# A change to a kernel

A Trainium2 kernel in raw Bass. Each change is traced through the code before it is run; then its result is given, and at the end why.

## The inputs

From the reference program:

~~~python
kernel_name = 'mk_metaformer_d1_conv_nchw512_r2_04bee0'
_drawn_inputs = setup_inputs
def setup_inputs(seed: int=0):
    np.random.seed(seed)
    _w = jnp.asarray
    def _rec_inputs():
        import jax
        import jax.numpy as jnp
        _gk = jax.random.key(seed)
        x = 1.508e-05 + 1 * jax.random.normal(jax.random.fold_in(_gk, 1), (8, 256, 64, 64), jnp.float32)
        return x
    x = _rec_inputs()
    def _L0_conv_setup():
        import jax, jax.numpy as jnp
        import numpy as np
        CHANNELS = [256, 128, 64, 32]
        key = jax.random.key(seed)
        x = jax.random.normal(key, (8, 256, 64, 64), dtype=jnp.float32)
        return {'x': x, 'ind': 0}
    _L0_conv_all = _L0_conv_setup()
    _L0_conv_in = {k: v for k, v in _L0_conv_all.items() if k in ()}
    del _L0_conv_all
    def _L0_ffn_setup():
        import jax, jax.numpy as jnp
        import numpy as np
        MARK_AX, OP_ADD, OP_SUB = (0, 1, 2)
        ALU_LO, ALU_HI = (16, 32)
        AX_CARRY_LO, AX_CARRY_HI = (48, 32)
        OPCODE_BASE = 40
        OUTPUT_LO, OUTPUT_HI, CARRY = (64, 72, 80)
        NIB_A, NIB_B, OP_START = (0, 1, 10)
        RESULT, CARRY_OUT = (50, 101)
        GE_POS, GE_DIM = (8, 80)
        OPC_ADD, OPC_SUB = (25, 26)
        B, S, D = (8, 2048, 256)
        def _decode_nibble(x, base):
            return jnp.argmax(x[..., base:base + 16] > 0.5, axis=-1).astype(x.dtype)
        def _pipeline(h, W, b):
            for i in range(3):
                h = jnp.einsum('bspd,od->bspo', h, W[i]) + b[i]
                if i < 2:
                    h = jax.nn.relu(h)
            return h
        key = jax.random.key(seed)
        kx, k1, k2, k3, k4 = jax.random.split(key, 5)
        x_bd = jax.random.uniform(kx, (B, S, D), dtype=jnp.float32)
        Wa = jax.random.normal(k1, (3, GE_DIM, GE_DIM), dtype=jnp.float32) * 0.05
        ba = jax.random.normal(k2, (3, GE_DIM), dtype=jnp.float32) * 0.05
        Ws = jax.random.normal(k3, (3, GE_DIM, GE_DIM), dtype=jnp.float32) * 0.05
        bs = jax.random.normal(k4, (3, GE_DIM), dtype=jnp.float32) * 0.05
        return {'x_bd': x_bd, 'Wa': Wa, 'ba': ba, 'Ws': Ws, 'bs': bs}
    _L0_ffn_all = _L0_ffn_setup()
    _L0_ffn_in = {k: v for k, v in _L0_ffn_all.items() if k in ('Wa', 'ba', 'Ws', 'bs')}
    del _L0_ffn_all
    return {'x': x, 'L0_ffn_Wa': _L0_ffn_in['Wa'], 'L0_ffn_ba': _L0_ffn_in['ba'], 'L0_ffn_Ws': _L0_ffn_in['Ws'], 'L0_ffn_bs': _L0_ffn_in['bs']}
def setup_inputs(seed=0):
    import zlib
    import numpy as np
    out = dict(_drawn_inputs(seed))
    spreads = {}
    factors = {}
    for name, (base, spread) in spreads.items():
        noise = np.random.default_rng([zlib.crc32(name.encode()), seed]).standard_normal(out[name].shape)
        drawn = base * np.exp(spread * noise) if base else spread * noise
        out[name] = jnp.asarray(drawn.astype(out[name].dtype))
    for name, factor in factors.items():
        out[name] = (out[name] * factor).astype(out[name].dtype)
    return out
~~~

## The kernel

This version passes the check below.

~~~python
from contextlib import ExitStack
import concourse.bass as bass
from concourse import mybir
F32 = mybir.dt.float32
F32R = mybir.dt.float32r
F16 = mybir.dt.float16
BF16 = mybir.dt.bfloat16
ALU = mybir.AluOpType
ACT = mybir.ActivationFunctionType
B, C, H, W = 8, 256, 64, 64
P = 128
D = 80
IMGS = P // H
PAIRS = B // IMGS
CW = 8
CHUNKS = W // CW
NCHUNK = PAIRS * CHUNKS
HALF = CW // 2
RING = 16
GROUPS = CW // 2
QC = 4
LATE = 1
EARLY = [q for q in range(QC) if q != LATE]
FIRST_PARTS = (0, W // 4, W // 2)
LAST_PARTS = (0, W // 4, W // 2, 3 * W // 4, W)
ALU_LO, ALU_HI, AX_LO, OP_COL, OUT_LO, OUT_HI, CARRY = 16, 32, 48, 65, 64, 72, 80
NIB = 16
UC = OP_COL + 2
OP_ADD_F = 35
RESULT = 50
CARRY_F = D - 1
MAIN = P - D
REM = D - MAIN
NV = 11
V_LO, V_HI, V_ONE = 6, 8, 10
PARTS = 3
ROWS = 2 * PARTS * NV
SCALE = 2048.0
MAGIC = 1.5 * 2.0 ** 23
K_ID, K_BAND, K_RANK, K_IOTA, K_ISA, K_ISS, K_T80, K_T81, K_EPS = 0, 128, 256, 304, 320, 321, 322, 323, 324
K_N = K_EPS + 2 * CW
B_CONV, B_L1M, B_L1R, B_L2, B_FT, B_Y, B_YT = 0, 2, 3, 4, 5, 6, 7
LAST_STEP = NCHUNK + 6
class Chain:
    def __init__(self, eng, sem, per):
        self.eng, self.sem, self.per, self.n = eng, sem, per, 0
    def turn(self, i, n=0):
        self.base, self.n = i * self.per, n
    def count(self, ins):
        ins.then_inc(self.sem, 1)
        self.n += 1
    def wait(self):
        wait(self.eng, self.sem, self.base + self.n)
    def end(self):
        assert self.n == self.per, (self.n, self.per)
def known(i):
    return isinstance(i, int)
def wait(eng, sem, value):
    if not known(value) or value > 0:
        eng.wait_ge(sem, value)
def chunk_at(t, j, pair, lag):
    c = t - lag
    if known(c) and not 0 <= c < NCHUNK:
        return None
    behind = 1 if lag > j else 0
    return c, (j - lag) % CHUNKS, (pair + behind) % 2
def tile_at(t, j, s, lag):
    behind = (lag - s + GROUPS - 1) // GROUPS
    c = t - 4 - behind
    if known(c) and not 0 <= c < NCHUNK:
        return None
    s = (s - lag) % GROUPS
    return GROUPS * c + s, s, c, (j - 4 - behind) % CHUNKS
def run_steps(eng, step):
    for t in range(CHUNKS):
        step(t, t, 0)
    with eng.Fori(1, PAIRS) as pair:
        for j in range(CHUNKS):
            with eng.register(f"pair_{eng.engine.name}_{j}") as copy:
                eng.reg_mov(copy, pair)
                here = eng.snap(copy, min_val=1, max_val=PAIRS - 1)
                step(here * CHUNKS + j, j, here)
    for t in range(NCHUNK, LAST_STEP):
        step(t, t % CHUNKS, t // CHUNKS)
def build(nc, x_d, wa_d, ba_d, ws_d, bs_d, cst_d, out_d):
    with ExitStack() as ctx:
        def sb(name, shape, dt):
            return ctx.enter_context(nc.sbuf_tensor(name, shape, dt))
        def sem(name):
            return ctx.enter_context(nc.semaphore(name))
        xbuf = sb("xbuf", [P, 2 * C * W], F32)
        n32 = sb("n32", [P, 2, HALF, C], F32)
        nhi = sb("nhi", [P, RING, C], F16)
        nlo = sb("nlo", [P, RING, C], F16)
        cst = sb("consts", [P, K_N], F32)
        band = sb("band", [P, P], F16)
        identb = sb("identb", [P, P], BF16)
        stat = sb("stat", [P, 2 * CW, 6], F32)
        s_sum = sb("s_sum", [P, 2 * CW], F32)
        s_dif = sb("s_dif", [P, 2 * CW], F32)
        s_m2 = sb("s_m2", [P, 2 * CW], F32)
        s_dd = sb("s_dd", [P, 2 * CW], F32)
        s_var = sb("s_var", [P, 2, 2 * CW], F32)
        s_sqrt = sb("s_sqrt", [P, 2, 2 * CW], F32)
        s_r0 = sb("s_r0", [P, 2 * CW], F32)
        s_nt = sb("s_nt", [P, 2 * CW], F32)
        s_nu = sb("s_nu", [P, 2 * CW], F32)
        mean = sb("mean", [P, 4, 2 * CW], F32)
        rstd = sb("rstd", [P, 4, 2 * CW], F32)
        rn = sb("rn", [P, 4, CW], F32)
        gain = sb("gain", [P, 4, CW], F32)
        shift = sb("shift", [P, 4, CW], F32)
        ut = sb("ut", [P, CW, UC], F32)
        u = sb("u", [P, CW, UC], F32)
        g = sb("g", [P, CW, 3 * NIB], F32)
        gw = sb("gw", [P, CW, 3, NIB], F32)
        mx1 = sb("mx1", [P, CW, 3], F32)
        nfree = sb("nfree", [P, CW, 3], F32)
        nhit = sb("nhit", [P, CW, 3], F32)
        marks = sb("marks", [P, CW, 3], F32)
        noadd = sb("noadd", [P, CW], F32)
        subraw = sb("subraw", [P, CW], F32)
        xres = sb("xres", [P, CW, 2], F32)
        msk = sb("msk", [P, 4, 3, CW], F32)
        val = sb("val", [P, CW, NV], BF16)
        feat = sb("feat", [P, 2, CW, P], BF16)
        featT = sb("featT", [P, 2, 2, 4 * P], BF16)
        h1m = sb("h1m", [P, 2, 512], F32)
        h1r = sb("h1r", [P, 2, 512], F32R)
        h2 = sb("h2", [P, 2 * GROUPS, 512], F32)
        ysb = sb("ysb", [P, 512], F32)
        ya = sb("ya", [P, CW, 2, 2], F32)
        ys = sb("ys", [P, CW, 2, 2], F32)
        yy = sb("yy", [P, CW, 2, 2], F32)
        yc = sb("yc", [P, CW, 2], F32)
        yr = sb("yr", [P, CW, 2], F32)
        yrr = sb("yrr", [P, CW, 2], F32)
        ycar = sb("ycar", [P, CW], F32)
        ycar2 = sb("ycar2", [P, CW], F32)
        hot = sb("hot", [P, CW, 2, NIB], F32)
        raw = h2[:, :, :].rearrange("p b n -> p (b n)")
        nat = raw[:, 0:2 * D].rearrange("p (k d) -> p k d", k=2)
        nat2, nat2r, nat3 = (raw[:, (2 + k) * P:(3 + k) * P] for k in range(3))
        tl = raw[:, 5 * P:5 * P + 5 * P // 2].bitcast(BF16) \
            .rearrange("p (k n) -> p k n", k=5)
        natb = sb("natb", [P, 2], F32)
        b2 = sb("b2", [P, 2], F32)
        base, res, res2 = (raw[:, k * P:k * P + 3 * NV].rearrange("p (k v) -> p k v", k=3) for k in (8, 9, 10))
        part = sb("part", [P, 3, PARTS, NV], BF16)
        w1 = sb("w1", [P, 5, P], BF16)
        w2m = sb("w2m", [P, P], F32)
        w2r = sb("w2r", [P, P], F32R)
        w3 = sb("w3", [P, 32], F32)
        ps = ctx.enter_context(nc.psum_tensor("ps", [P, 8, 512], F32))
        ftp = ps[:, B_FT, :].bitcast(BF16)
        ytv = ps[:, B_YT, :].rearrange("p (b m o) -> p b m o", b=CW, m=2)
        cst_loaded = sem("cst_loaded")
        w_loaded = sem("w_loaded")
        zeroed = sem("zeroed")
        band_ready = sem("band_ready")
        setup_v = sem("setup_v")
        setup_pe = sem("setup_pe")
        first_loaded = [sem(f"first_loaded{i}") for i in range(len(FIRST_PARTS) - 1)]
        x_loaded = sem("x_loaded")
        stored = [sem(f"stored{q}") for q in range(QC)]
        last_stored = sem("last_stored")
        ln = sem("ln")
        var_ready = sem("var_ready")
        sqrt_ready = sem("sqrt_ready")
        fin_ready = sem("fin_ready")
        n_ready = sem("n_ready")
        hi_ready = sem("hi_ready")
        lo_ready = sem("lo_ready")
        conv_done = sem("conv_done")
        x1_done = sem("x1_done")
        u_read = sem("u_read")
        dec = sem("dec")
        rank_ready = sem("rank_ready")
        top_ready = sem("top_ready")
        feat_ready = sem("feat_ready")
        ft_done = sem("ft_done")
        ft_copied = sem("ft_copied")
        l1m_done = sem("l1m_done")
        l1r_done = sem("l1r_done")
        h1m_ready = sem("h1m_ready")
        h1hi_ready = sem("h1hi_ready")
        h1lo_ready = sem("h1lo_ready")
        l2_done = sem("l2_done")
        h2_ready = sem("h2_ready")
        l3_done = sem("l3_done")
        y_copied = sem("y_copied")
        yt_done = sem("yt_done")
        y_read = sem("y_read")
        out_ready = sem("out_ready")
        hotc = sem("hotc")
        def xview(parity):
            lo = parity * (C * W)
            return xbuf[:, bass.ds(lo, C * W)].rearrange("p (c w) -> p w c", w=W)
        def over(ap, shape):
            return ap.broadcast_to(shape)
        block = ctx.enter_context(nc.Block())
        @block.sync
        def _(sp):
            def tile_part(parity, img, q):
                n = C // QC * W
                return xbuf[img * H:(img + 1) * H, bass.ds(parity * (C * W) + q * n, n)] \
                    .rearrange("p (c w) -> p c w", w=W)
            def dram_part(ap, pair, img, q):
                cs = slice(q * (C // QC), (q + 1) * (C // QC))
                return ap[bass.ds(pair * IMGS + img, 1), cs].rearrange("b c h w -> (b h) c w")
            def load(pair, parity, q):
                for img in range(IMGS):
                    sp.dma_start(tile_part(parity, img, q), dram_part(x_d, pair, img, q)).then_inc(x_loaded, 16)
            def store(pair, q):
                for img in range(IMGS):
                    sp.dma_start(dram_part(out_d, pair, img, q), tile_part(pair % 2, img, q)) \
                        .then_inc(stored[q], 16)
            def columns(parity, img, c0, c1, w0, w1):
                return xbuf[img * H:(img + 1) * H, bass.ds(parity * (C * W) + c0 * W, (c1 - c0) * W)] \
                    .rearrange("p (c w) -> p c w", w=W)[:, :, w0:w1]
            def image(ap, b, c0, c1, w0, w1):
                return ap[b:b + 1, c0:c1, :, w0:w1].rearrange("b c h w -> (b h) c w")
            def load_weights():
                sp.wait_ge(zeroed, 1)
                loads = [
                    (nat[0:D, 0, :], wa_d[0]), (nat[D:P, 0, :], ws_d[0, 0:MAIN]),
                    (nat2[0:D, 0:D], wa_d[1]), (nat2[0:D, D:P], ws_d[1, :, 0:MAIN]),
                    (natb[0:D, 0:1], ba_d[0].unsqueeze(1)), (natb[D:P, 0:1], bs_d[0, 0:MAIN].unsqueeze(1)),
                    (b2[0:D, 0:1], ba_d[1].unsqueeze(1)), (b2[0:D, 1:2], bs_d[1].unsqueeze(1)),
                ]
                for q in range(4):
                    rows = slice(REM * q, REM * (q + 1))
                    loads += [(nat[rows, 1, :], ws_d[0, MAIN:D]), (nat2r[0:D, rows], ws_d[1, :, MAIN:D]),
                              (natb[rows, 1:2], bs_d[0, MAIN:D].unsqueeze(1))]
                for i, (w_d, b_d, f) in enumerate(((wa_d, ba_d, RESULT), (wa_d, ba_d, CARRY_F),
                                                   (ws_d, bs_d, RESULT), (ws_d, bs_d, CARRY_F))):
                    at = D + i // 2
                    loads += [(nat3[i:i + 1, 0:D], w_d[2, f:f + 1]), (nat3[i:i + 1, at:at + 1], b_d[2:3, f:f + 1])]
                assert len(loads) == W_DMAS
                for dst, src in loads:
                    sp.dma_start(dst, src).then_inc(w_loaded, 16)
            per_pair = 16 * IMGS * QC
            sp.dma_start(cst[:, :], cst_d).then_inc(cst_loaded, 16)
            for i, (w0, w1) in enumerate(zip(FIRST_PARTS, FIRST_PARTS[1:])):
                for img in range(IMGS):
                    sp.dma_start(columns(0, img, 0, C, w0, w1), image(x_d, img, 0, C, w0, w1)) \
                        .then_inc(first_loaded[i], 16)
                if i == 0:
                    load_weights()
            for q in range(QC):
                for img in range(IMGS):
                    part = q * C // QC, (q + 1) * C // QC, FIRST_PARTS[-1], W
                    sp.dma_start(columns(0, img, *part), image(x_d, img, *part)).then_inc(x_loaded, 16)
            sp.wait_ge(x_loaded, per_pair)
            for q in range(QC):
                load(1, 1, q)
            def leave(pair):
                sp.wait_ge(out_ready, (pair + 1) * CHUNKS)
                for q in EARLY:
                    store(pair, q)
            def leave_late(pair):
                sp.wait_ge(hotc, (pair + 1) * (CHUNKS * HOT_STEPS))
                store(pair, LATE)
            def enter(pair, q):
                sp.wait_ge(stored[q], 16 * IMGS * (pair + 1))
                load(pair + 2, pair % 2, q)
            with sp.Fori(0, PAIRS - 2) as pair:
                sp.wait_ge(x_loaded, per_pair * (pair + 2))
                leave(pair)
                for q in EARLY:
                    enter(pair, q)
                leave_late(pair)
                enter(pair, LATE)
            leave(PAIRS - 2)
            leave_late(PAIRS - 2)
            pair, left = PAIRS - 1, 0
            late = (LATE * C // QC, (LATE + 1) * C // QC)
            for w0, w1 in zip(LAST_PARTS, LAST_PARTS[1:]):
                chunks = pair * CHUNKS + w1 // CW
                for c0, c1 in ((0, late[0]), (late[1], C), late):
                    if (c0, c1) != late:
                        sp.wait_ge(out_ready, chunks)
                    else:
                        sp.wait_ge(hotc, chunks * HOT_STEPS)
                    for img in range(IMGS):
                        b = pair * IMGS + img
                        sp.dma_start(image(out_d, b, c0, c1, w0, w1),
                                     columns(pair % 2, img, c0, c1, w0, w1)).then_inc(last_stored, 16)
                        left += 16
            for q in range(QC):
                sp.wait_ge(stored[q], 16 * IMGS * (PAIRS - 1))
            sp.wait_ge(last_stored, left)
        @block.vector
        def _(v):
            v.memset(nat2[:, :], 0.0)
            v.memset(nat2r[:, :], 0.0)
            v.memset(nat3[:, :], 0.0)
            v.memset(b2[:, :], 0.0)
            v.memset(base[:, :, :], 0.0).then_inc(zeroed, 1)
            v.memset(tl[:, :, :], 0.0)
            v.memset(feat[:, :, :, :], 0.0)
            v.memset(stat[:, :, :], 0.0)
            v.memset(val[:, :, V_ONE:V_ONE + 1], 1.0).then_inc(zeroed, 1)
            n_setup = [0]
            def done(ins):
                n_setup[0] += 1
                ins.then_inc(setup_v, 1)
                v.wait_ge(setup_v, n_setup[0])
            v.wait_ge(zeroed, 2)
            v.wait_ge(cst_loaded, 16)
            v.tensor_copy(identb[:, :], cst[:, K_ID:K_ID + P])
            v.tensor_copy(band[:, :], cst[:, K_BAND:K_BAND + P]).then_inc(band_ready, 1)
            def setup_parts():
                v.wait_ge(w_loaded, W_DMAS * 16)
                for k in range(2):
                    for j in range(PARTS):
                        v.tensor_copy(base[:, k, 2 * j:2 * j + 2], nat[:, k, OP_ADD_F:OP_ADD_F + 2])
                    for at in (V_LO, V_HI):
                        v.tensor_copy(base[:, k, at:at + 2], nat[:, k, 0:2])
                    v.tensor_copy(base[:, k, V_ONE:V_ONE + 1], natb[:, k:k + 1])
                done(v.tensor_copy(base[:, 2, 0:2], b2[:, :]))
                done(v.tensor_copy(part[:, :, 0, :], base[:, :, :]))
                done(v.tensor_tensor(res[:, :, :], base[:, :, :], part[:, :, 0, :], ALU.subtract))
                done(v.tensor_copy(part[:, :, 1, :], res[:, :, :]))
                done(v.tensor_tensor(res2[:, :, :], res[:, :, :], part[:, :, 1, :], ALU.subtract))
                done(v.tensor_copy(part[:, :, 2, :], res2[:, :, :]))
                flat = part[:, :, :, :].rearrange("p k j v -> p k (j v)")
                half = PARTS * NV
                for pos in range(2):
                    v.tensor_scalar(tl[:, pos, 0:half], flat[:, 0, :], cst[:, K_ISA:K_ISA + 1], None, ALU.mult)
                    v.tensor_scalar(tl[:, pos, half:2 * half], flat[:, 0, :], cst[:, K_ISS:K_ISS + 1], None, ALU.mult)
                    v.tensor_copy(tl[:, 2 + pos, half:2 * half], flat[:, 1, :])
                for m in range(2):
                    for j in range(PARTS):
                        at = (m * PARTS + j) * NV + V_ONE
                        if j == 0:
                            one = K_T80 if m == 0 else K_T81
                            ins = v.tensor_tensor(tl[:, 4, at:at + 1], part[:, 2, j, m:m + 1], cst[:, one:one + 1],
                                                  ALU.add)
                        else:
                            ins = v.tensor_copy(tl[:, 4, at:at + 1], part[:, 2, j, m:m + 1])
                done(ins)
                for k in range(4):
                    at = V_HI if k % 2 == 0 else V_LO
                    rows = tl[:, k, 0:ROWS].rearrange("p (r v) -> p r v", v=NV)
                    ins = v.memset(rows[:, :, at:at + 2], 0.0)
                done(ins)
            def setup_weights():
                v.wait_ge(setup_pe, 1)
                v.tensor_copy(w1[:, :, :], ftp[:, 0:5 * P].rearrange("p (k n) -> p k n", k=5))
                wt = ps[:, B_YT, :].rearrange("p (k n) -> p k n", k=4)
                v.tensor_copy(w2m[:, :], wt[:, 0, :])
                v.tensor_copy(w3[:, :], wt[:, 2, 0:32])
                done(v.tensor_copy(w2r[:, :], wt[:, 1, :]))
                for q in (1, 3):
                    rows = slice(32 * q, 32 * q + 32)
                    ins = v.tensor_tensor(w2r[rows, :], wt[rows, 1, :], w2r[rows, :], ALU.subtract)
                done(ins)
                assert n_setup[0] == SETUP_V
            lnc = Chain(v, ln, LN_STEPS)
            hc = Chain(v, hotc, HOT_STEPS)
            four = [P, CW, 2, 2]
            hot_shape = [P, CW, 2, NIB]
            def variance(i, t, j):
                lnc.wait()
                if i == 0:
                    wait(v, out_ready, t - 5)
                    v.tensor_tensor(s_sum[:, :], stat[:, :, 1], stat[:, :, 4], ALU.add)
                    v.tensor_tensor(s_dif[:, :], stat[:, :, 1], stat[:, :, 4], ALU.subtract)
                    lnc.count(v.tensor_tensor(s_m2[:, :], stat[:, :, 2], stat[:, :, 5], ALU.add))
                elif i == 1:
                    v.tensor_scalar(mean[:, j % 4, :], s_sum[:, :], 0.5, None, ALU.mult)
                    v.scalar_tensor_tensor(s_dd[:, :], s_dif[:, :], 0.25, s_dif[:, :], ALU.mult, ALU.mult)
                    lnc.count(v.scalar_tensor_tensor(s_m2[:, :], s_m2[:, :], 1.0 / C,
                                                     cst[:, K_EPS:K_EPS + 2 * CW], ALU.mult, ALU.add))
                else:
                    lnc.count(v.tensor_tensor(s_var[:, j % 2, :], s_m2[:, :], s_dd[:, :], ALU.add))
            def sigma(i, t, j):
                k, b = (j - 1) % 4, (j - 1) % 2
                if i == 0:
                    lnc.turn(t - 1, AGG_STEPS)
                    v.wait_ge(sqrt_ready, t)
                    lnc.count(v.reciprocal(s_r0[:, :], s_sqrt[:, b, :]))
                    return
                lnc.wait()
                if i == 1:
                    lnc.count(v.scalar_tensor_tensor(s_nt[:, :], s_r0[:, :], -0.5, s_r0[:, :], ALU.mult, ALU.mult))
                elif i == 2:
                    lnc.count(v.tensor_tensor(s_nu[:, :], s_nt[:, :], s_var[:, b, :], ALU.mult))
                elif i == 3:
                    lnc.count(v.scalar_tensor_tensor(rstd[:, k, :], s_nu[:, :], 1.5, s_r0[:, :], ALU.add, ALU.mult))
                    lnc.end()
                else:
                    v.tensor_scalar(rn[:, k, :], rstd[:, k, 0:CW], SCALE / 9.0, None, ALU.mult)
                    v.tensor_scalar(gain[:, k, :], rstd[:, k, CW:], 1.0, None, ALU.add)
                    v.scalar_tensor_tensor(shift[:, k, :], mean[:, k, CW:], -1.0, rstd[:, k, CW:],
                                           ALU.mult, ALU.mult).then_inc(fin_ready, 1)
            def result(i, last, k):
                c, jc, par = last
                cols = xview(par)[:, jc * CW:(jc + 1) * CW, :]
                add, sub, act = (msk[:, k, n, :] for n in range(3))
                if i == 0:
                    hc.turn(c)
                    hc.wait()
                    v.wait_ge(feat_ready, c + 1)
                    v.wait_ge(yt_done, c + 1)
                    v.tensor_tensor(ya[:, :, :, :], ytv[:, :, :, 0:2],
                                    over(add.unsqueeze(2).unsqueeze(3), four), ALU.mult)
                    v.tensor_tensor(ys[:, :, :, :], ytv[:, :, :, 2:4],
                                    over(sub.unsqueeze(2).unsqueeze(3), four), ALU.mult).then_inc(y_read, 1)
                    return
                if i == 1:
                    v.wait_ge(y_read, c + 1)
                    hc.count(v.tensor_tensor(yy[:, :, :, :], ya[:, :, :, :], ys[:, :, :, :], ALU.add))
                    return
                hc.wait()
                if i == 2:
                    v.tensor_scalar(ycar[:, :], yy[:, :, 1, 1], 0.5, None, ALU.is_gt)
                    hc.count(v.tensor_scalar(yc[:, :, :], yy[:, :, :, 0], 0.0, float(NIB - 1), ALU.max, ALU.min))
                elif i == 3:
                    v.tensor_tensor(ycar2[:, :], ycar[:, :], act, ALU.mult)
                    hc.count(v.tensor_scalar(yr[:, :, :], yc[:, :, :], MAGIC, MAGIC, ALU.add, ALU.subtract))
                elif i == 4:
                    hc.count(v.scalar_tensor_tensor(yrr[:, :, :], yr[:, :, :], 1.0,
                                                    over(act.unsqueeze(2), [P, CW, 2]), ALU.add, ALU.mult))
                elif i == 5:
                    hc.count(v.tensor_tensor(hot[:, :, :, :],
                                             over(cst[:, K_IOTA:K_IOTA + NIB].unsqueeze(1).unsqueeze(2), hot_shape),
                                             over(yrr[:, :, :].unsqueeze(3), hot_shape), ALU.is_equal))
                elif i in (6, 7):
                    at = OUT_LO if i == 6 else OUT_HI
                    v.wait_ge(out_ready, c + 1)
                    hc.count(v.scalar_tensor_tensor(cols[:, :, at:at + NIB], hot[:, :, i - 6, :], 2.0,
                                                    cols[:, :, at:at + NIB], ALU.mult, ALU.add))
                else:
                    hc.count(v.tensor_tensor(cols[:, :, CARRY], cols[:, :, CARRY], ycar2[:, :], ALU.add))
                    hc.end()
            def step(t, j, pair):
                first = chunk_at(t, j, pair, 0)
                norm = chunk_at(t, j, pair, 1)
                conv = chunk_at(t, j, pair, 2)
                tok = chunk_at(t, j, pair, 3)
                last = chunk_at(t, j, pair, 6)
                ends = not known(t) or t <= NCHUNK + 1
                begins = not known(t) or 1 <= t <= NCHUNK + 2
                def finish(i):
                    if begins:
                        sigma(i, t, j)
                def put(i):
                    if last:
                        result(i, last, (j - 6) % 4)
                def normalise(w):
                    if norm:
                        c, jc, par = norm
                        if w == 0:
                            v.wait_ge(fin_ready, t)
                        if w % HALF == 0:
                            wait(v, lo_ready, 2 * c + w // HALF - 1)
                        k = (j - 1) % 4
                        ins = v.tensor_scalar(n32[:, w // HALF, w % HALF, :], xview(par)[:, jc * CW + w, :],
                                              mean[:, k, w:w + 1], rn[:, k, w:w + 1], ALU.subtract, ALU.mult)
                        if w % HALF == HALF - 1:
                            ins.then_inc(n_ready, 1)
                def x_statistics(i):
                    if first:
                        c, jc, par = first
                        return v.bn_stats(stat[:, i, :], xview(par)[:, jc * CW + i, :])
                def x1_statistics(i):
                    if conv:
                        c, jc, par = conv
                        return v.bn_stats(stat[:, CW + i, :], xview(par)[:, jc * CW + i, :])
                def add_convolution(s):
                    if conv:
                        c, jc, par = conv
                        w = jc * CW + 2 * s
                        pair_cols = xview(par)[:, w:w + 2, :]
                        v.wait_ge(conv_done, 4 * c + s + 1)
                        v.tensor_tensor(pair_cols, ps[:, B_CONV + s % 2, :].rearrange("p (w c) -> p w c", w=2),
                                        pair_cols, ALU.add).then_inc(x1_done, 1)
                def low_parts(s):
                    if conv and s > 0:
                        v.wait_ge(x1_done, 4 * conv[0] + s)
                    tile = tile_at(t, j, s, 2)
                    if tile:
                        tau, i = tile[:2]
                        low = h1r[64:, i % 2, :]
                        v.wait_ge(h1hi_ready, tau + 1)
                        v.scalar_tensor_tensor(low, ps[64:, B_L1R, :], 0.0, low,
                                               ALU.max, ALU.subtract).then_inc(h1lo_ready, 1)
                if known(t) and t == 3:
                    setup_parts()
                if known(t) and t == 4:
                    setup_weights()
                low_parts(0)
                finish(0)
                if known(t) and t * CW in FIRST_PARTS[:-1]:
                    v.wait_ge(first_loaded[FIRST_PARTS.index(t * CW)], 16 * IMGS)
                elif first and (t * CW == FIRST_PARTS[-1] if known(t) else j == 0):
                    v.wait_ge(x_loaded, (pair + 1) * 16 * IMGS * QC)
                add_convolution(0)
                finish(1)
                x_statistics(0)
                finish(2)
                finish(3)
                x_statistics(1)
                finish(4)
                for w in range(HALF):
                    normalise(w)
                low_parts(1)
                x1_statistics(0)
                x1_statistics(1)
                add_convolution(1)
                x_statistics(2)
                x_statistics(3)
                for w in range(HALF, CW):
                    put(w - HALF)
                    normalise(w)
                low_parts(2)
                x1_statistics(2)
                add_convolution(2)
                x_statistics(4)
                x1_statistics(3)
                put(4)
                x_statistics(5)
                if tok:
                    v.wait_ge(rank_ready, tok[0] + 1)
                    v.tensor_reduce(mx1[:, :, :], gw[:, :, :, :], mybir.AxisListType.X,
                                    ALU.max).then_inc(top_ready, 1)
                low_parts(3)
                x1_statistics(4)
                add_convolution(3)
                x_statistics(6)
                x1_statistics(5)
                counted = x_statistics(7)
                if conv:
                    v.wait_ge(x1_done, 4 * conv[0] + 4)
                put(5)
                x1_statistics(6)
                counted = x1_statistics(7) or counted
                if ends:
                    lnc.turn(t)
                    lnc.count(counted)
                for i in range(3):
                    if ends:
                        variance(i, t, j)
                    put(6 + i)
            run_steps(v, step)
        @block.gpsimd
        def _(pool):
            dc = Chain(pool, dec, DEC_STEPS)
            def step(t, j, pair):
                norm = chunk_at(t, j, pair, 1)
                tok = chunk_at(t, j, pair, 3)
                k4 = (j - 3) % 4
                def low_parts(h):
                    c, jc, par = norm
                    at = (jc * CW + h * HALF) % RING
                    pool.wait_ge(hi_ready, 2 * c + h + 1)
                    pool.tensor_tensor(nlo[:, at:at + HALF, :], n32[:, h, :, :], nhi[:, at:at + HALF, :],
                                       ALU.subtract).then_inc(lo_ready, 1)
                if tok:
                    c, jc, par = tok
                    dc.turn(c)
                    dc.wait()
                    pool.wait_ge(fin_ready, t)
                    shape = [P, CW, UC]
                    dc.count(pool.tensor_tensor(ut[:, :, :], xview(par)[:, jc * CW:(jc + 1) * CW, 0:UC],
                                               over(mean[:, (j - 1) % 4, CW:].unsqueeze(2), shape), ALU.subtract))
                    dc.wait()
                    pool.tensor_tensor(u[:, :, :], ut[:, :, :],
                                       over(rstd[:, (j - 1) % 4, CW:].unsqueeze(2), shape),
                                       ALU.mult).then_inc(u_read, 1)
                    pool.wait_ge(u_read, c + 1)
                    wait(pool, hotc, (c - 3) * HOT_STEPS)
                if norm:
                    low_parts(0)
                if tok:
                    if known(c) and c == 0:
                        pool.wait_ge(zeroed, 2)
                        pool.wait_ge(cst_loaded, 16)
                    add, sub, act = (msk[:, k4, i, :] for i in range(3))
                    pool.tensor_scalar(g[:, :, :], u[:, :, ALU_LO:ALU_LO + 3 * NIB], 0.5, None, ALU.is_gt)
                    pool.tensor_scalar(marks[:, :, :], u[:, :, 0:3], 0.5, None, ALU.is_gt)
                    dc.count(pool.tensor_copy(val[:, :, 0:2], u[:, :, OP_COL:OP_COL + 2]))
                    dc.wait()
                    rank = cst[:, K_RANK:K_RANK + 3 * NIB]
                    pool.tensor_tensor(gw[:, :, :, :].rearrange("p b k n -> p b (k n)"), g[:, :, :],
                                       over(rank.unsqueeze(1), [P, CW, 3 * NIB]), ALU.mult).then_inc(rank_ready, 1)
                    pool.tensor_tensor(add, marks[:, :, 0], marks[:, :, 1], ALU.mult)
                    pool.tensor_tensor(subraw[:, :], marks[:, :, 0], marks[:, :, 2], ALU.mult)
                    pool.tensor_scalar(noadd[:, :], marks[:, :, 1], -1.0, 1.0, ALU.mult, ALU.add)
                    dc.count(pool.tensor_tensor(xres[:, :, :], u[:, :, OP_COL:OP_COL + 2], val[:, :, 0:2],
                                               ALU.subtract))
                    dc.wait()
                    pool.tensor_tensor(sub, subraw[:, :], noadd[:, :], ALU.mult)
                    dc.count(pool.tensor_copy(val[:, :, 2:4], xres[:, :, :]))
                    dc.wait()
                    pool.tensor_tensor(act, add, sub, ALU.add)
                    dc.count(pool.tensor_tensor(val[:, :, 4:6], xres[:, :, :], val[:, :, 2:4], ALU.subtract))
                if norm:
                    low_parts(1)
                if tok:
                    c = tok[0]
                    pool.wait_ge(top_ready, c + 1)
                    pool.tensor_tensor(nfree[:, :, :], over(rank[:, 0:1].unsqueeze(1), [P, CW, 3]), mx1[:, :, :],
                                       ALU.subtract)
                    dc.count(pool.tensor_scalar(nhit[:, :, :], mx1[:, :, :], 0.5, None, ALU.is_gt))
                    dc.wait()
                    pool.tensor_tensor(val[:, :, V_LO:V_LO + 2], nfree[:, :, 0:3:2], nhit[:, :, 0:3:2], ALU.mult)
                    dc.count(pool.tensor_tensor(val[:, :, V_HI:V_HI + 2],
                                               over(nfree[:, :, 1:2], [P, CW, 2]),
                                               over(nhit[:, :, 1:2], [P, CW, 2]), ALU.mult))
                    dc.wait()
                    wait(pool, ft_done, c - 1)
                    half = PARTS * NV
                    shape = [P, CW, PARTS, NV]
                    for m, mask in enumerate((add, sub)):
                        ins = pool.tensor_tensor(
                            feat[:, (j + 1) % 2, :, m * half:(m + 1) * half].rearrange("p b (j v) -> p b j v", v=NV),
                            over(val[:, :, :].unsqueeze(2), shape), over(mask.unsqueeze(2).unsqueeze(3), shape),
                            ALU.mult)
                    ins.then_inc(feat_ready, 1)
                    dc.end()
                    pool.wait_ge(feat_ready, c + 1)
            run_steps(pool, step)
        @block.scalar
        def _(act):
            def step(t, j, pair):
                norm = chunk_at(t, j, pair, 1)
                tok = chunk_at(t, j, pair, 3)
                ffn = chunk_at(t, j, pair, 4)
                back = chunk_at(t, j, pair, 5)
                for s in range(GROUPS):
                    tile = tile_at(t, j, s, 1)
                    if tile:
                        tau = tile[0]
                        act.wait_ge(l1r_done, tau + 1)
                        wait(act, l2_done, tau - 1)
                        act.activation(h1r[:, tile[1] % 2, :], ps[:, B_L1R, :], ACT.Relu).then_inc(h1hi_ready, 1)
                        act.wait_ge(l1m_done, tau + 1)
                        act.activation(h1m[:, tile[1] % 2, :], ps[:, B_L1M, :], ACT.Relu).then_inc(h1m_ready, 1)
                    if s == 0 and ffn:
                        c, jc, par = ffn
                        act.wait_ge(ft_done, c + 1)
                        wait(act, l2_done, 4 * c - 4)
                        act.activation(featT[:, jc % 2, :, :].rearrange("p a n -> p (a n)"), ftp,
                                       ACT.Copy).then_inc(ft_copied, 1)
                    if norm and s < 2:
                        c, jc, par = norm
                        at = (jc * CW + s * HALF) % RING
                        act.wait_ge(n_ready, 2 * c + s + 1)
                        wait(act, conv_done, 2 * (2 * c + s) - 5)
                        act.activation(nhi[:, at:at + HALF, :], n32[:, s, :, :], ACT.Copy).then_inc(hi_ready, 1)
                    tile = tile_at(t, j, s, 2)
                    if tile:
                        tau, i, c, jc = tile
                        act.wait_ge(l2_done, tau + 1)
                        wait(act, l3_done, c - 1)
                        act.activation(h2[:, GROUPS * (jc % 2) + i, :], ps[:, B_L2, :],
                                       ACT.Relu).then_inc(h2_ready, 1)
                    if s == 3 and back:
                        c = back[0]
                        act.wait_ge(l3_done, c + 1)
                        wait(act, yt_done, c)
                        act.activation(ysb[:, :], ps[:, B_Y, :], ACT.Copy).then_inc(y_copied, 1)
                    if tok:
                        c, jc, par = tok
                        if s == 0:
                            act.wait_ge(u_read, c + 1)
                        k = (j - 1) % 4
                        for w in (2 * s, 2 * s + 1):
                            col = xview(par)[:, jc * CW + w, :]
                            ins = act.activation(col, col, ACT.Identity, bias=shift[:, k, w:w + 1],
                                                 scale=gain[:, k, w:w + 1])
                        if s == 3:
                            ins.then_inc(out_ready, 1)
                if not known(t) or t <= NCHUNK + 1:
                    act.wait_ge(ln, LN_STEPS * t + AGG_STEPS)
                    act.activation(s_sqrt[:, j % 2, :], s_var[:, j % 2, :], ACT.Sqrt).then_inc(sqrt_ready, 1)
            run_steps(act, step)
        @block.tensor
        def _(pe):
            pe.wait_ge(band_ready, 1)
            ident = cst[:, K_ID:K_ID + P]
            def setup_weights():
                pe.wait_ge(setup_v, SETUP_V - 2)
                for k in range(5):
                    pe.transpose(ftp[:, k * P:(k + 1) * P], tl[:, k, :], identb[:, :])
                for k, src in enumerate((nat2, nat2r, nat3)):
                    ins = pe.transpose(ps[:, B_YT, k * P:(k + 1) * P], src[:, :], ident)
                ins.then_inc(setup_pe, 1)
            def convolve(conv, s):
                c, jc, par = conv
                w = jc * CW + 2 * s
                bank = ps[:, B_CONV + s % 2, :].rearrange("p (w c) -> p w c", w=2)
                pieces = []
                for d in (0, -1, 1):
                    if 0 <= w + d and w + d + 2 <= W and (w + d) % RING != RING - 1:
                        pieces.append((0, 2, (w + d) % RING))
                    else:
                        pieces += [(i, 1, (w + d + i) % RING) for i in range(2) if 0 <= w + d + i < W]
                wait(pe, x1_done, 4 * c + s - 1)
                if s in (0, 1, 3):
                    pe.wait_ge(lo_ready, 2 * c + (1 if s == 0 else 2 if s == 1 or jc == CHUNKS - 1 else 3))
                n = 0
                for src in (nhi, nlo):
                    for i, k, at in pieces:
                        n += 1
                        ins = pe.matmul(bank[:, i:i + k, :], band[:, :], src[:, at:at + k, :],
                                        start=n == 1, stop=n == 2 * len(pieces))
                ins.then_inc(conv_done, 1)
            def step(t, j, pair):
                conv = chunk_at(t, j, pair, 2)
                ffn = chunk_at(t, j, pair, 4)
                back = chunk_at(t, j, pair, 5)
                last = chunk_at(t, j, pair, 6)
                if known(t) and t == 3:
                    setup_weights()
                if known(t) and t == 4:
                    pe.wait_ge(setup_v, SETUP_V)
                for s in range(GROUPS):
                    if conv:
                        convolve(conv, s)
                    if s == 0 and ffn:
                        c, jc, par = ffn
                        pe.wait_ge(feat_ready, c + 1)
                        wait(pe, ft_copied, c)
                        for b in range(CW):
                            at = (b % 2) * 4 * P + b // 2 * P
                            ins = pe.transpose(ftp[:, at:at + P], feat[:, jc % 2, b, :], identb[:, :])
                        ins.then_inc(ft_done, 1)
                    tile = tile_at(t, j, s, 1)
                    if tile:
                        tau, i, c, jc = tile
                        if i == 0:
                            pe.wait_ge(ft_copied, c + 1)
                        rhs = featT[:, jc % 2, i // 2, :]
                        wait(pe, h1lo_ready, tau)
                        pe.matmul(ps[:, B_L1R, :], w1[:, 2 + i % 2, :], rhs, start=True,
                                  stop=True).then_inc(l1r_done, 1)
                        wait(pe, h1m_ready, tau)
                        pe.matmul(ps[:, B_L1M, :], w1[:, i % 2, :], rhs, start=True, stop=True).then_inc(l1m_done, 1)
                    tile = tile_at(t, j, s, 2)
                    if tile:
                        tau, i, c, jc = tile
                        pe.wait_ge(h1m_ready, tau + 1)
                        wait(pe, h2_ready, tau)
                        pe.matmul(ps[:, B_L2, :], w1[:, 4, :], featT[:, jc % 2, i // 2, :], start=True, stop=False)
                        pe.matmul(ps[:, B_L2, :], w2m[:, :], h1m[:, i % 2, :], start=False, stop=False)
                        pe.wait_ge(h1lo_ready, tau + 1)
                        pe.matmul(ps[:, B_L2, :], w2r[:, :], h1r[:, i % 2, :], start=False,
                                  stop=True).then_inc(l2_done, 1)
                    if s == 2 and back:
                        c, jc, par = back
                        wait(pe, y_copied, c)
                        pe.wait_ge(h2_ready, 4 * c + 4)
                        for i in range(GROUPS):
                            ins = pe.matmul(ps[32 * i:32 * i + 32, B_Y, :], w3[:, :],
                                            h2[:, GROUPS * (jc % 2) + i, :], start=True, stop=True)
                        ins.then_inc(l3_done, 1)
                    if s == 0 and last:
                        c = last[0]
                        pe.wait_ge(y_copied, c + 1)
                        wait(pe, y_read, c)
                        for q in range(4):
                            ins = pe.transpose(ps[:, B_YT, q * P:(q + 1) * P], ysb[:, q * P:(q + 1) * P], ident)
                        ins.then_inc(yt_done, 1)
            run_steps(pe, step)
W_DMAS = 8 + 12 + 8
SETUP_V = 10
AGG_STEPS, LN_STEPS = 4, 8
HOT_STEPS = 8
DEC_STEPS = 7
def constants():
    import numpy as np
    k = np.zeros((P, K_N), np.float32)
    k[:, K_ID:K_ID + P] = np.eye(P)
    rows = np.arange(P)
    near = (np.abs(rows[:, None] - rows[None, :]) <= 1) & (rows[:, None] // H == rows[None, :] // H)
    k[:, K_BAND:K_BAND + P] = near / SCALE
    k[:, K_RANK:K_RANK + 3 * NIB] = np.tile(NIB - np.arange(NIB), 3)
    k[:, K_IOTA:K_IOTA + NIB] = np.arange(NIB) + 1
    k[:, K_ISA] = rows < D
    k[:, K_ISS] = rows >= D
    k[:, K_T80] = rows == D
    k[:, K_T81] = rows == D + 1
    k[:, K_EPS:K_EPS + CW] = 1e-6
    k[:, K_EPS + CW:] = 1e-5
    return k
def kernel(x, L0_ffn_Wa, L0_ffn_ba, L0_ffn_Ws, L0_ffn_bs):
    import numpy as np
    import concourse.bacc as bacc
    from concourse.bass_utils import run_bass_kernel_spmd
    nc = bacc.Bacc("TRN2", target_bir_lowering=False, num_devices=1)
    arrays = {"x": x, "wa": L0_ffn_Wa, "ba": L0_ffn_ba, "ws": L0_ffn_Ws, "bs": L0_ffn_bs, "cst": constants()}
    arrays = {k: np.ascontiguousarray(a) for k, a in arrays.items()}
    aps = [nc.dram_tensor(k, a.shape, mybir.dt.from_np(a.dtype), kind="ExternalInput").ap()
           for k, a in arrays.items()]
    out = nc.dram_tensor("out", (B, C, H, W), F32, kind="ExternalOutput").ap()
    build(nc, *aps, out)
    r = run_bass_kernel_spmd(nc, [arrays], core_ids=[0])
    return r.results[0]["out"]
~~~

## The check

Each version is built for the chip and then run in the instruction-level simulator with its race detector on. The run must end, and the outputs must be finite and agree with the reference within bounds. A version can fail by a data race, a semaphore race, a deadlock, NaN or inf, wrong values, a read of memory that it has not written, or a refusal by the build. The simulator fills memory that was never written with NaN and refuses most reads of bytes that still belong to an earlier tile.

## Change 1, to the kernel above

~~~diff
--- before.py
+++ after.py
@@ -95,11 +95,7 @@
         cst = sb("consts", [P, K_N], F32)
         band = sb("band", [P, P], F16)
         identb = sb("identb", [P, P], BF16)
-        stat = sb("stat", [P, 2 * CW, 6], F32)
-        s_sum = sb("s_sum", [P, 2 * CW], F32)
-        s_dif = sb("s_dif", [P, 2 * CW], F32)
-        s_m2 = sb("s_m2", [P, 2 * CW], F32)
-        s_dd = sb("s_dd", [P, 2 * CW], F32)
+        stat = sb("stat", [P, 2 * CW, 3], F32)
         s_var = sb("s_var", [P, 2, 2 * CW], F32)
         s_sqrt = sb("s_sqrt", [P, 2, 2 * CW], F32)
         s_r0 = sb("s_r0", [P, 2 * CW], F32)
@@ -361,20 +357,12 @@
             hc = Chain(v, hotc, HOT_STEPS)
             four = [P, CW, 2, 2]
             hot_shape = [P, CW, 2, NIB]
-            def variance(i, t, j):
+            def variance(t, j):
                 lnc.wait()
-                if i == 0:
-                    wait(v, out_ready, t - 5)
-                    v.tensor_tensor(s_sum[:, :], stat[:, :, 1], stat[:, :, 4], ALU.add)
-                    v.tensor_tensor(s_dif[:, :], stat[:, :, 1], stat[:, :, 4], ALU.subtract)
-                    lnc.count(v.tensor_tensor(s_m2[:, :], stat[:, :, 2], stat[:, :, 5], ALU.add))
-                elif i == 1:
-                    v.tensor_scalar(mean[:, j % 4, :], s_sum[:, :], 0.5, None, ALU.mult)
-                    v.scalar_tensor_tensor(s_dd[:, :], s_dif[:, :], 0.25, s_dif[:, :], ALU.mult, ALU.mult)
-                    lnc.count(v.scalar_tensor_tensor(s_m2[:, :], s_m2[:, :], 1.0 / C,
-                                                     cst[:, K_EPS:K_EPS + 2 * CW], ALU.mult, ALU.add))
-                else:
-                    lnc.count(v.tensor_tensor(s_var[:, j % 2, :], s_m2[:, :], s_dd[:, :], ALU.add))
+                wait(v, out_ready, t - 5)
+                lnc.count(v.scalar_tensor_tensor(s_var[:, j % 2, :], stat[:, :, 2], 1.0 / C,
+                                                 cst[:, K_EPS:K_EPS + 2 * CW], ALU.mult, ALU.add))
+                v.tensor_copy(mean[:, j % 4, :], stat[:, :, 1])
             def sigma(i, t, j):
                 k, b = (j - 1) % 4, (j - 1) % 2
                 if i == 0:
@@ -461,14 +449,17 @@
                                               mean[:, k, w:w + 1], rn[:, k, w:w + 1], ALU.subtract, ALU.mult)
                         if w % HALF == HALF - 1:
                             ins.then_inc(n_ready, 1)
-                def x_statistics(i):
+                def statistics(chunk, at, s):
+                    c, jc, par = chunk
+                    w = jc * CW + 2 * s
+                    return v.bn_stats(stat[:, at + 2 * s:at + 2 * s + 2, :].rearrange("p w n -> p (w n)"),
+                                      xview(par)[:, w:w + 2, :].rearrange("p w c -> p c w"))
+                def x_statistics(s):
                     if first:
-                        c, jc, par = first
-                        return v.bn_stats(stat[:, i, :], xview(par)[:, jc * CW + i, :])
-                def x1_statistics(i):
+                        return statistics(first, 0, s)
+                def x1_statistics(s):
                     if conv:
-                        c, jc, par = conv
-                        return v.bn_stats(stat[:, CW + i, :], xview(par)[:, jc * CW + i, :])
+                        return statistics(conv, CW, s)
                 def add_convolution(s):
                     if conv:
                         c, jc, par = conv
@@ -501,49 +492,43 @@
                 finish(1)
                 x_statistics(0)
                 finish(2)
-                finish(3)
-                x_statistics(1)
-                finish(4)
-                for w in range(HALF):
+                for w in range(2):
+                    finish(3 + w)
                     normalise(w)
+                normalise(2)
+                normalise(3)
                 low_parts(1)
                 x1_statistics(0)
-                x1_statistics(1)
                 add_convolution(1)
-                x_statistics(2)
-                x_statistics(3)
+                x_statistics(1)
                 for w in range(HALF, CW):
                     put(w - HALF)
                     normalise(w)
                 low_parts(2)
-                x1_statistics(2)
+                x1_statistics(1)
+                put(4)
                 add_convolution(2)
-                x_statistics(4)
-                x1_statistics(3)
-                put(4)
-                x_statistics(5)
+                x_statistics(2)
                 if tok:
                     v.wait_ge(rank_ready, tok[0] + 1)
                     v.tensor_reduce(mx1[:, :, :], gw[:, :, :, :], mybir.AxisListType.X,
                                     ALU.max).then_inc(top_ready, 1)
                 low_parts(3)
-                x1_statistics(4)
+                x1_statistics(2)
+                put(5)
                 add_convolution(3)
-                x_statistics(6)
-                x1_statistics(5)
-                counted = x_statistics(7)
+                put(6)
+                counted = x_statistics(3)
                 if conv:
                     v.wait_ge(x1_done, 4 * conv[0] + 4)
-                put(5)
-                x1_statistics(6)
-                counted = x1_statistics(7) or counted
+                put(7)
+                counted = x1_statistics(3) or counted
                 if ends:
                     lnc.turn(t)
                     lnc.count(counted)
-                for i in range(3):
-                    if ends:
-                        variance(i, t, j)
-                    put(6 + i)
+                put(8)
+                if ends:
+                    variance(t, j)
             run_steps(v, step)
         @block.gpsimd
         def _(pool):
@@ -768,7 +753,7 @@
             run_steps(pe, step)
 W_DMAS = 8 + 12 + 8
 SETUP_V = 10
-AGG_STEPS, LN_STEPS = 4, 8
+AGG_STEPS, LN_STEPS = 2, 6
 HOT_STEPS = 8
 DEC_STEPS = 7
 def constants():
~~~

### Trace

1. Hunks in order.
   - Buffers: `stat` shrinks from `[P, 16, 6]` to `[P, 16, 3]`; `s_sum`, `s_dif`, `s_m2`, `s_dd` go.
   - `variance(t, j)` becomes one wait on `ln`, one on `out_ready`, one counted instruction writing `s_var`, and an uncounted `tensor_copy` into `mean`.
   - `statistics(chunk, at, s)` replaces the per-column `bn_stats` with one over two columns, writing two rows of `stat`.
   - The order in `step` changes: `finish(3)`, `finish(4)`, `normalise(0..3)`, the statistics, and `put(4)` to `put(8)`; `variance` comes last.
   - `AGG_STEPS, LN_STEPS` go from 4, 8 to 2, 6.

2. Space: five SBUF buffers shrink or vanish and none is added. Do any uses of the removed names remain? The only printed uses were in the old `variance`, which is replaced. This closes.

3. `bn_stats` values. The old code read fields 1 and 4 as two half means and 2 and 5 as two half sums of squares: `s_sum * 0.5`, `(M2a + M2b) / C` and `0.25 * dif^2`. The two halves of one column are the alternate elements of the stream. The new input is `xview(par)[:, w:w + 2, :].rearrange("p w c -> p c w")`, shape `[128, 256, 2]` with w innermost, so alternate elements belong to columns w and w+1, 256 each. Six outputs fall on `stat[:, at+2s, 0:3]` and `stat[:, at+2s+1, 0:3]`, since the flattened view is 6 wide. Then `stat[:, :, 2] / C + eps` is the variance of a full column and `stat[:, :, 1]` is its mean. The arithmetic agrees. Whether the builder accepts a three-dimensional input of 512 elements here is not printed, and the Trainium skill does not say; a small doubt stays.

4. Coverage of `stat`: s = 0..3 with `at = 0` gives rows 0..7, and with `at = CW` rows 8..15. At t = 0 there is no `conv`, and rows 8..15 hold zero from `v.memset(stat[:, :, :], 0.0)`. So `s_var` there is eps, and nothing is unwritten.

5. The `ln` chain. At step t: `lnc.turn(t)` gives base 6t, n = 0; `lnc.count(counted)` makes n = 1; `variance` waits for 6t+1 and counts to n = 2 = `AGG_STEPS`. ScalarE waits for `LN_STEPS * t + AGG_STEPS`, which is 2 at t = 0 and 8 at t = 1. At step t+1, `sigma(0)` does `lnc.turn(t, 2)` and counts 3; `sigma(1)`, `sigma(2)`, `sigma(3)` count 4, 5, 6, and `lnc.end()` asserts 6 == 6. The constants agree with the chain.

6. The copy into `mean` carries no increment. Can `shift` read it stale? `sigma(4)` reads `mean[:, k, CW:]` after `lnc.wait()`, for a count made by `sigma(3)`. That instruction follows the copy on VectorE, whose queue the Trainium skill's TensorE page calls strict FIFO, and `sigma(0)` lies between them as well. Pool reads `mean` only after `fin_ready`. The write is covered through these later increments.

7. Can `x_statistics(0)` of step t+1 overwrite `stat` under the copy's read? `finish(1)` stands in front of it and waits for the count of `sigma(0)`, which was issued after the copy. That orders the two whenever `begins` holds, and `begins` holds from t = 1 to t = `NCHUNK + 2`, past the last `x_statistics`.

8. Now the new order in `step`:
   `for w in range(2):`
   `    finish(3 + w)`
   `    normalise(w)`
   Unrolled, it is `finish(3)`, `normalise(0)`, `finish(4)`, `normalise(1)`. The old order was `finish(3)`, `x_statistics(1)`, `finish(4)`, and only then `normalise(0)`.
   What does `normalise(0)` wait for? In it stand `if w == 0:` and `v.wait_ge(fin_ready, t)`. What raises `fin_ready`? The only printed increment is on `shift` in the last branch of `sigma`, `ALU.mult, ALU.mult).then_inc(fin_ready, 1)`, which runs for i = 4, that is in `finish(4)`. So a wait on VectorE now precedes, in VectorE's own stream, the increment that has to meet it.

9. Run by hand.
   t = 0: `begins` is false (`1 <= 0`), so no `sigma`; `norm` is `chunk_at(0, 0, 0, 1)` with c = -1, hence None. `normalise` emits nothing. Statistics and `variance` run, and `ln` reaches 2. ScalarE computes the square root and raises `sqrt_ready` to 1.
   t = 1: `begins` is true. `finish(0)` waits for `sqrt_ready` 1, which arrives, and `ln` reaches 3. `finish(1)` makes it 4, `x_statistics(0)` runs, `finish(2)` makes it 5, and `finish(3)` makes it 6. Then `normalise(0)`: `norm` is chunk 0, so `v.wait_ge(fin_ready, 1)` is issued. `fin_ready` is 0, because no `sigma(4)` has been issued yet. The first one stands directly behind this wait in the same in-order stream.

10. Could another engine raise `fin_ready`? Pool only waits for it (`pool.wait_ge(fin_ready, t)`, at t = 3 first). ScalarE, TensorE and the sync queue do not name it. Could the wait be satisfied by an earlier step's surplus? Each step with `begins` gives exactly one increment, so `fin_ready` before `finish(4)` of step t is t - 1, one short at every step: t = 1 has 0 against 1, and a middle trip such as t = 20 would have 19 against 20. Could the wait be skipped? It is guarded by `if norm` and `w == 0` alone, both true at t = 1.
    VectorE therefore stops at t = 1 for ever. ScalarE then stops for want of `n_ready`, Pool behind `hi_ready`, TensorE behind `lo_ready`, and the sync queue behind `out_ready`.

11. Remaining places, briefly. The puts run 0..8 in order once per step, and `hc.end()` still comes at `put(8)`. `put(6)` and `put(7)` wait for `out_ready` c+1 with c = t - 6; ScalarE makes that increment at step c+3, well before. `x1_statistics(1)` precedes `add_convolution(2)`, and `low_parts(2)` waits for `x1_done` 4c+2, so columns 2 and 3 are finished by then. `x1_statistics(2)` follows the wait for 4c+3, and `x1_statistics(3)` the one for 4c+4. `low_parts(1)` covers `x1_statistics(0)`.

12. Weighing. The statistics, chain and copy close; the one open doubt there is whether the builder takes the wide `bn_stats` operand. The wait for `fin_ready` in front of its own producer fails on every schedule, at the second step, before any wrong value could reach the output. At t = 0 no unordered access was found that would be reported sooner. The forecast is a hang, with VectorE waiting on an increment that it has yet to issue itself.

Verdict before the run: it deadlocks (chance of passing: 3 in 100).

### Result

The version deadlocked.

~~~text
DeadlockException: Deadlock detected!
simulate(): machine quiescent with 62 timeline(s) still parked — deadlock:
  core 0 I-3284: parked on SemWait { wait: SyncWait { sync_type: semaphore, id: 119, ant_name: Some("hi_ready"), wait_mode: sem_ge_imm, wait_value: Some(1), wait_reg: None }, receive_overhead_ns: 35 }
  core 0 I-349: parked on SemWait { wait: SyncWait { sync_type: semaphore, id: 117, ant_name: Some("fin_ready"), wait_mode: sem_ge_imm, wait_value: Some(1), wait_reg: None }, receive_overhead_ns: 7 }
[cut]
~~~

## Trying a fix

Steps 8 to 10 found this fault. I-349, parked on `fin_ready` with value 1, matches VectorE's wait in `normalise(0)` at t = 1; I-3284, on `hi_ready` 1, is consistent with Pool behind it. The message is cut; `finish(4)` must precede every `normalise`.

~~~diff
--- before.py
+++ after.py
@@ -493,9 +493,8 @@
                 x_statistics(0)
                 finish(2)
-                for w in range(2):
-                    finish(3 + w)
+                finish(3)
+                finish(4)
+                for w in range(HALF):
                     normalise(w)
-                normalise(2)
-                normalise(3)
                 low_parts(1)
                 x1_statistics(0)
~~~

`finish(4)` now issues the t-th increment of `fin_ready` before `normalise(0)` waits for t, and `finish(3)` still brings `ln` to 6t, as `finish(4)` requires. No count or buffer changes. What remains is what the hang hid: the two-column `bn_stats`, with its interleaved input of 512 elements, and the uncounted copy into `mean`, covered by the later count of `sigma(0)`. Both look sound, so a pass is likely. Chance of passing: 88 in 100.

The patched version passed the check.

The run confirms that the check passes with `finish(3)` and `finish(4)` ahead of every `normalise`, and the two-column `bn_stats` and the uncounted copy into `mean` passed in the same run; neither of the last two was tested alone, and the patched version was not run on a chip. The patch cures the fault. It gives up only the interleaving of `finish(4)` with `normalise(0)`, which could not work, since `normalise(0)` needs the `rn` that `finish(4)` writes.

## Why change 1 failed

The deciding rule comes from the code and the Trainium skill's PSUM page: VectorE has one instruction stream and its queue is strict FIFO, so a wait that only a later instruction of that stream can meet never ends.

A chip would hang too (not run): no other engine raises `fin_ready`, so nothing there could meet the wait either.

Before the change, `finish(4)` stood before the first `normalise`.

The trace in hindsight. The forecast was right. Step 8 decided it by unrolling the loop and placing the wait for `fin_ready` ahead of its sole increment. Steps 9 and 10 hold: `ln` reaches 6 at t = 1, `fin_ready` is 0 against 1, and no other engine raises it. Step 3 left open whether the builder takes a `bn_stats` input of `[128, 256, 2]`. The patched version keeps that operand, so the doubt is settled for the build, and its agreement with the reference supports the field arithmetic. The `ln` constants 2 and 6 and the uncounted copy into `mean` also stand in the patched version. The trace named no second fault, and the run of the patched version showed none.

To carry over. When a change interleaves two sequences of steps on one engine, unroll the merged order and check that each semaphore wait still stands after the increment that meets it, if that increment is issued by the same engine.
